# A change to a kernel

A Trainium2 kernel in raw Bass. Each change is traced through the code before it is run; then its result is given, and at the end why.

## The inputs

From the reference program:

~~~python
kernel_name = 'mk_gnn_resnorm_d1_gnn_r8_119b18'
_drawn_inputs = setup_inputs
def setup_inputs(seed: int=0):
    np.random.seed(seed)
    _w = jnp.asarray
    def _rec_inputs():
        import jax
        import jax.numpy as jnp
        _gk = jax.random.key(seed)
        x = -0.0003713 + 1 * jax.random.normal(jax.random.fold_in(_gk, 1), (12500, 128), jnp.float32)
        _s = jax.random.randint(jax.random.fold_in(_gk, 2), (100000,), 0, 12500, jnp.int32)
        _d = jax.random.randint(jax.random.fold_in(_gk, 3), (100000,), 0, 12500, jnp.int32)
        _loop = jnp.arange(12500, dtype=jnp.int32)
        src = jnp.concatenate([_s, _d, _loop])
        dst = jnp.concatenate([_d, _s, _loop])
        _o = jnp.argsort(dst, stable=True)
        src = src[_o]
        dst = dst[_o]
        edge_type_8 = jax.random.randint(jax.random.fold_in(_gk, 12), (212500,), 0, 8, jnp.int32)
        return (x, src, dst, edge_type_8)
    x, src, dst, edge_type_8 = _rec_inputs()
    def _L0_gnn_setup():
        import jax, jax.numpy as jnp
        import numpy as np
        N_NODES = 12500
        N_EDGES = 75000
        HID = 128
        N_ETYPES = 8
        key = jax.random.key(seed)
        ks = jax.random.split(key, 10)
        s = 1.0 / np.sqrt(HID)
        return {'h': jax.random.normal(ks[0], (N_NODES, HID), dtype=jnp.float32), 'edge_index': jax.random.randint(ks[1], (2, N_EDGES), 0, N_NODES, dtype=jnp.int64), 'edge_type': jax.random.randint(ks[2], (N_EDGES,), 0, N_ETYPES, dtype=jnp.int64), 'message_W': jax.random.uniform(ks[3], (N_ETYPES, HID, HID), jnp.float32, -s, s), 'message_b': jax.random.uniform(ks[4], (N_ETYPES, HID), jnp.float32, -s, s), 'gru_w_ih': jax.random.uniform(ks[5], (3 * HID, HID), jnp.float32, -s, s), 'gru_w_hh': jax.random.uniform(ks[6], (3 * HID, HID), jnp.float32, -s, s), 'gru_b_ih': jax.random.uniform(ks[7], (3 * HID,), jnp.float32, -s, s), 'gru_b_hh': jax.random.uniform(ks[8], (3 * HID,), jnp.float32, -s, s)}
    _L0_gnn_all = _L0_gnn_setup()
    _L0_gnn_in = {k: v for k, v in _L0_gnn_all.items() if k in ('message_W', 'message_b', 'gru_w_ih', 'gru_w_hh', 'gru_b_ih', 'gru_b_hh')}
    del _L0_gnn_all
    return {'x': x, 'src': src, 'dst': dst, 'edge_type_8': edge_type_8, 'L0_gnn_message_W': _L0_gnn_in['message_W'], 'L0_gnn_message_b': _L0_gnn_in['message_b'], 'L0_gnn_gru_w_ih': _L0_gnn_in['gru_w_ih'], 'L0_gnn_gru_w_hh': _L0_gnn_in['gru_w_hh'], 'L0_gnn_gru_b_ih': _L0_gnn_in['gru_b_ih'], 'L0_gnn_gru_b_hh': _L0_gnn_in['gru_b_hh']}
def setup_inputs(seed=0):
    import zlib
    import numpy as np
    out = dict(_drawn_inputs(seed))
    spreads = {}
    factors = {'L0_gnn_gru_b_ih': 4.308, 'L0_gnn_gru_b_hh': 5.666}
    for name, (base, spread) in spreads.items():
        noise = np.random.default_rng([zlib.crc32(name.encode()), seed]).standard_normal(out[name].shape)
        drawn = base * np.exp(spread * noise) if base else spread * noise
        out[name] = jnp.asarray(drawn.astype(out[name].dtype))
    for name, factor in factors.items():
        out[name] = (out[name] * factor).astype(out[name].dtype)
    return out
~~~

## The kernel

This version passes the check below. Parts that the changes do not touch are left out, as marked.

~~~python
from contextlib import ExitStack
import concourse.bass as bass
from concourse import mybir
P = 128
F32 = mybir.dt.float32
BF16 = mybir.dt.bfloat16
I32 = mybir.dt.int32
ALU = mybir.AluOpType
ACT = mybir.ActivationFunctionType
AX = mybir.AxisListType.X
EPS = 1e-5
NEWTON = 3
def gnn_kernel(nc, x, src, dst, etype, w_msg, b_msg, w_ih, w_hh, b_ih, b_hh, out):
    ds = bass.ds
    NODES, HID = x.shape
    EDGES = src.shape[0]
    TYPES = w_msg.shape[0]
    TILES = -(-EDGES // P)
    NODE_TILES = -(-NODES // P)
    ROUND = -(-TILES // NODE_TILES)
    GROUPS = (6, 6, 5)
    START = (0, 6, 12)
    SPAN = 16
    CODES = SPAN * TYPES
    WINDOW = 64
    LAG = 2
    LAST = TILES - (NODE_TILES - 1) * ROUND
    LAST_GROUPS = 2
    assert sum(GROUPS) == ROUND and LAST == GROUPS[0] + GROUPS[1] and HID == P
    BLOCKS = -(-TILES // P)
    FULL = EDGES // P - (BLOCKS - 1) * P
    REST = EDGES % P
    COLS = BLOCKS * P
    PAD_ROW = NODES + P
    ACC_ROWS = (NODE_TILES + 1) * P
    NODE_LAST = NODES - (NODE_TILES - 1) * P
    GATE = 3 * HID
    assert PAD_ROW < ACC_ROWS and NODES - 1 + WINDOW <= ACC_ROWS
    LOTS = (0, 18 * P, 34 * P, 60 * P, ACC_ROWS)
    N_MESSAGES_ZERO = 4
    PARTS = 3
    acc = nc.dram_tensor("message_rows", (ACC_ROWS, HID), F32, kind="Internal").ap()
    ctx = ExitStack()
    with ctx:
        def sb(name, shape, dt=F32):
            return ctx.enter_context(nc.sbuf_tensor(name, shape, dt))
        def pb(name):
            return ctx.enter_context(nc.psum_tensor(name, [P, 512], F32))
        def sem(name):
            return ctx.enter_context(nc.semaphore(name))
        dst_rows = sb("dst_rows", [P, BLOCKS, P], I32)
        src_rows = sb("src_rows", [P, BLOCKS, P], I32)
        type_rows = sb("type_rows", [P, BLOCKS, P], I32)
        src_f = sb("src_f", [P, BLOCKS, P])
        type_f = sb("type_f", [P, BLOCKS, P])
        rel_f = sb("rel_f", [P, BLOCKS, P])
        src_T = sb("src_T", [P, COLS])
        type_T = sb("type_T", [P, COLS])
        rel_T = sb("rel_T", [P, COLS])
        code_T = sb("code_T", [P, COLS])
        ROW = NODE_TILES * ROUND
        first_dst = sb("first_dst", [1, ROW], I32)
        offset = sb("offset", [1, ROW], I32)
        round_dst = sb("round_dst", [NODE_TILES, ROUND], I32)
        round_off = sb("round_off", [NODE_TILES, ROUND])
        round_rise = sb("round_rise", [NODE_TILES, ROUND])
        bound = sb("bound", [1, NODE_TILES], I32)
        ahead = sb("ahead", [1, NODE_TILES])
        seam = sb("seam", [1, NODE_TILES])
        extremes = sb("extremes", [P, 10])
        bad = sb("bad", [P, 10])
        bad_sum = sb("bad_sum", [1, 1])
        fits = sb("fits", [1, 1], I32)
        ident = sb("ident", [P, P])
        ones = sb("ones", [P, P])
        row0 = sb("row0", [P, P])
        earlier = sb("earlier", [P, P])
        iota_i = sb("iota_i", [P, CODES], I32)
        iota_f = sb("iota_f", [P, CODES])
        spare_i = sb("spare_i", [P, 1], I32)
        spare_f = sb("spare_f", [P, 1])
        w_type = sb("w_type", [P, TYPES, HID])
        b_type = sb("b_type", [P, HID])
        b_wide = sb("b_wide", [P, TYPES * HID])
        w_ih_rows = sb("w_ih_rows", [P, 3, HID])
        w_hh_rows = sb("w_hh_rows", [P, 3, HID])
        w_ih_T = sb("w_ih_T", [P, GATE])
        w_hh_T = sb("w_hh_T", [P, GATE])
        bi_row = sb("bi_row", [1, GATE])
        bh_row = sb("bh_row", [1, GATE])
        gate_bias = sb("gate_bias", [1, 512])
        bias_rest = sb("bias_rest", [1, 512])
        bias_part = [sb(f"bias_part{n}", [1, 512], BF16) for n in range(PARTS)]
        bias_parts = sb("bias_parts", [P, 512], BF16)
        rows012 = sb("rows012", [P, P], BF16)
        zeros_f = sb("zeros_f", [P, 512])
        idx = sb("idx", [P, ROUND], I32)
        rows = sb("rows", [P, ROUND, HID])
        node_mask = [sb(f"node_mask{c}", [P, n, SPAN], BF16) for c, n in enumerate(GROUPS)]
        type_mask = [sb(f"type_mask{c}", [P, n, P], BF16) for c, n in enumerate(GROUPS)]
        onehot = [sb(f"onehot{c}", [P, n, CODES]) for c, n in enumerate(GROUPS)]
        sums = sb("sums", [P, TYPES, 3, WINDOW])
        counts = sb("counts", [P, 3, WINDOW])
        messages_T = sb("messages_T", [P, ACC_ROWS])
        def pair(name, cols, dt=F32):
            return [sb(f"{name}{s}", [P, cols], dt) for s in range(2)]
        x_next = pair("x_next", HID)
        x_tile = [sb("x_tile0", [P, HID]), x_next[1]]
        x_T = pair("x_T", P)
        messages = pair("messages", P)
        out_tile = pair("out_tile", HID)
        t_y = pair("t_y", HID)
        rz = pair("rz", 2 * HID)
        t_rh = pair("t_rh", HID)
# ... lines 115 to 121 left out
        var_eps = pair("var_eps", 1)
        half_bits = pair("half_bits", 1, I32)
        root_a = pair("root_a", 1)
        root_b = pair("root_b", 1)
        rstd = pair("rstd", 1)
        g_dst_T = src_f[:, :, :].rearrange("p b e -> p (b e)")
        g_square = [onehot[0][:, k, :] for k in range(GROUPS[0])]
        g_idx = sb("g_idx", [P, 1], I32)
        g_col = sb("g_col", [P, 1])
        g_wide = g_square[0]
        g_types = sb("g_types", [P, TYPES])
        g_rows = sb("g_rows", [P, HID])
        g_rows_T = g_square[1]
# ... lines 135 to 138 left out
        g_rise = sb("g_rise", [P, 1])
        g_row = sb("g_row", [P, 1], I32)
        g_msg = g_square[4]
        g_sum = g_square[5]
        g_acc = sb("g_acc", [P, HID])
        agg = [pb(f"agg{c}") for c in range(3)]
        cnt = pb("cnt")
        codes = pb("codes")
        msg = pb("msg")
        gates = [pb("gates"), agg[2]]
        xt = [pb("xt"), cnt]
        filled = sem("filled")
        dst_in = sem("dst_in")
# ... lines 152 to 163 left out
        bias_in = sem("bias_in")
        banks_zero = sem("banks_zero")
        messages_zero = sem("messages_zero")
        offset_ready = sem("offset_ready")
        rel_ready = sem("rel_ready")
        codes_ready = sem("codes_ready")
        code_T_ready = sem("code_T_ready")
        src_f_ready = sem("src_f_ready")
        type_f_ready = sem("type_f_ready")
        turned = sem("turned")
        turned_copied = sem("turned_copied")
        bad_ready = sem("bad_ready")
        bad_summed = sem("bad_summed")
        fits_ready = sem("fits_ready")
        gathered = [sem(f"gathered{k}") for k in range(ROUND)]
        idx_ready = [sem(f"idx_ready{c}") for c in range(3)]
        node_mask_ready = [sem(f"node_mask_ready{c}") for c in range(3)]
        type_mask_ready = [sem(f"type_mask_ready{c}") for c in range(3)]
        onehot_ready = [sem(f"onehot_ready{c}") for c in range(3)]
        tiles_done = [sem(f"tiles_done{c}") for c in range(3)]
        sums_read = [sem(f"sums_read{c}") for c in range(3)]
        sums_copied = [sem(f"sums_copied{c}") for c in range(3)]
        counts_read = sem("counts_read")
        counts_copied = sem("counts_copied")
        applied = sem("applied")
        window_added = [sem(f"window_added{c}") for c in range(2)]
        added = sem("added")
        x_in = sem("x_in")
        last_x_in = sem("last_x_in")
        x_kept = sem("x_kept")
        xt_ready = sem("xt_ready")
        xt_copied = sem("xt_copied")
# ... lines 196 to 229 left out
        TURNS = [(a, b0, min(4, BLOCKS - b0)) for a in range(3) for b0 in range(0, BLOCKS, 4)]
        PAIR = (NODE_TILES - 2, NODE_TILES - 1)
        assert LAG == len(PAIR)
        N_FILLED = 5
        N_CONSTS = 6
        N_ZEROED = 6
        def load_flag(engine):
            engine.wait_ge(fits_ready, 1)
            return nc.values_load(fits[0:1, 0:1], engines=[engine.engine], min_val=0, max_val=1,
                                  skip_runtime_bounds_check_because="it is a product of comparisons")
        def groups_of(last):
            return range(LAST_GROUPS if last else 3)
        def of(j):
            return int(isinstance(j, int) and j == NODE_TILES - 1)
        def since(r, first):
            return not isinstance(r, int) or r >= first
        def each_round(engine, body):
            for r in range(LAG + 2):
                body(r, False)
            with engine.Fori(LAG + 2, NODE_TILES - 2) as r:
                body(r, False)
            body(NODE_TILES - 2, False)
            body(NODE_TILES - 1, True)
        def each_node_tile(engine, body):
            body(0)
            with engine.Fori(1, NODE_TILES) as j:
                body(j)
        def wait_used(engine, semaphore, count):
            if not (isinstance(count, int) and count == 0):
                engine.wait_ge(semaphore, count)
        @block.sync
        def _(sp):
            def load_rows(tile, values, done):
                whole = (BLOCKS - 1) * P * P
                sp.dma_start(tile[:, 1:BLOCKS - 1, :],
                             values[P * P:whole].rearrange("(b p e) -> p b e", p=P, e=P)).then_inc(done, 16)
                sp.dma_start(tile[0:FULL, BLOCKS - 1, :],
                             values[whole:whole + FULL * P].rearrange("(p e) -> p e", e=P)).then_inc(done, 16)
                sp.dma_start(tile[FULL:FULL + 1, BLOCKS - 1, 0:REST],
                             values[EDGES - REST:EDGES].rearrange("(p e) -> p e", p=1)).then_inc(done, 16)
# ... lines 270 to 279 left out
            sp.dma_start(w_type[:, :, :], w_msg.rearrange("t h d -> h t d")).then_inc(weights_in, 16)
            sp.dma_start(b_type[0:TYPES, :], b_msg).then_inc(weights_in, 16)
            sp.dma_start(b_wide[0:1, :], b_msg.rearrange("(o t) d -> o (t d)", o=1)).then_inc(weights_in, 16)
            sp.dma_start(bi_row[0:1, :], b_ih.rearrange("(o n) -> o n", o=1)).then_inc(weights_in, 16)
            sp.dma_start(bh_row[0:1, :], b_hh.rearrange("(o n) -> o n", o=1)).then_inc(weights_in, 16)
            def load_x(j, n=P, own=False):
                wait_used(sp, x_kept, 0 if own else j)
                sp.dma_start(x_next[own][0:n, :], x[ds(j * P, n), :]).then_inc(last_x_in if own else x_in, 16)
            def store_out(j, n=P, own=False):
                sp.wait_ge(out_ready, j + 1)
                sp.dma_start(out[ds(j * P, n), :], out_tile[own][0:n, :]).then_inc(out_stored, 16)
            def node_tiles(own):
                load_x(0)
                sp.wait_ge(bias_split, 1)
                for n in range(PARTS):
                    sp.dma_start(bias_parts[n:n + 1, :], bias_part[n][0:1, :]).then_inc(bias_in, 16)
                with sp.Fori(0, NODE_TILES - 3) as j:
                    load_x(j + 1)
                    store_out(j)
# ... lines 299 to 301 left out
                store_out(NODE_TILES - 3)
                if not own:
                    load_x(NODE_TILES - 1, NODE_LAST, own)
                store_out(NODE_TILES - 2)
                store_out(NODE_TILES - 1, NODE_LAST, own)
                sp.wait_ge(out_stored, 16 * NODE_TILES)
            flag = load_flag(sp)
            with sp.If(flag):
                node_tiles(own=True)
            with sp.Else():
                sp.wait_ge(g_added, 16 * (TILES + 1))
                def load_acc(j):
                    wait_used(sp, g_acc_copied, j)
                    sp.dma_start(g_acc[:, :], acc[ds(j * P, P), :]).then_inc(g_acc_in, 16)
                each_node_tile(sp, load_acc)
                node_tiles(own=False)
        @block.gpsimd
        def _(pool):
            nc.gpsimd.memset(ident[:], 0.0).then_inc(consts, 1)
            nc.gpsimd.memset(ones[:], 1.0).then_inc(consts, 1)
            nc.gpsimd.iota(iota_i[:], pattern=[[1, CODES]], base=0, channel_multiplier=0).then_inc(consts, 1)
            nc.gpsimd.iota(bound[:], pattern=[[P, NODE_TILES]], base=-P * (LAG - 1),
                           channel_multiplier=0).then_inc(consts, 1)
            nc.gpsimd.iota(spare_i[:], pattern=[[0, 1]], base=NODES, channel_multiplier=1).then_inc(consts, 1)
            pool.wait_ge(consts, 5)
            nc.gpsimd.affine_select(out=ident[:], in_=ident[:], compare_op=ALU.not_equal, fill=1.0, base=0,
                                    pattern=[[-1, P]], channel_multiplier=1)
            nc.gpsimd.affine_select(out=earlier[:], in_=ones[:], compare_op=ALU.is_gt, fill=0.0, base=0,
                                    pattern=[[-1, P]], channel_multiplier=1).then_inc(consts, 1)
            def gather_group(due, c):
                pool.wait_ge(idx_ready[c], due)
                for k in range(START[c], START[c] + GROUPS[c]):
                    nc.gpsimd.indirect_dma_start(
                        out=rows[:, k, :], out_offset=None, in_=x[:, :],
                        in_offset=bass.IndirectOffsetOnAxis(ap=idx[:, k:k + 1], axis=0),
                    ).then_inc(gathered[k], 16)
            nc.gpsimd.memset(messages_T[:, LOTS[0]:LOTS[1]], 0.0).then_inc(messages_zero, 1)
            for c in range(3):
                gather_group(1, c)
            flag = load_flag(pool)
            with pool.If(flag):
                with pool.Fori(2, NODE_TILES) as due:
                    for c in range(3):
                        pool.wait_ge(fits_ready, 1)
                        gather_group(due, c)
                for c in groups_of(last=True):
                    gather_group(NODE_TILES, c)
            with pool.Else():
                pool.wait_ge(messages_zero, N_MESSAGES_ZERO)
                nc.gpsimd.dma_start(acc.rearrange("(p r) d -> p (r d)", p=P), messages_T[:, :]).then_inc(g_added, 16)
                pool.wait_ge(g_added, 16)
                with pool.Fori(1, TILES + 1) as due:
                    pool.wait_ge(fits_ready, 1)
                    pool.wait_ge(g_idx_ready, due)
                    nc.gpsimd.indirect_dma_start(
                        out=g_rows[:, :], out_offset=None, in_=x[:, :],
                        in_offset=bass.IndirectOffsetOnAxis(ap=g_idx[:, 0:1], axis=0),
                    ).then_inc(g_gathered, 16)
                    pool.wait_ge(fits_ready, 1)
                    pool.wait_ge(g_sum_copied, due)
                    nc.gpsimd.indirect_dma_start(
                        out=acc[:, :], out_offset=bass.IndirectOffsetOnAxis(ap=g_row[:, 0:1], axis=0),
                        in_=g_sum[:, :], in_offset=None, compute_op=ALU.add,
                    ).then_inc(g_added, 16)
                    pool.wait_ge(g_added, (due + 1) * 16)
        @block.scalar
        def _(act):
            act.wait_ge(src0_in, 16)
            nc.scalar.activation(src_f[:, 0, :], src_rows[:, 0, :], ACT.Copy).then_inc(src0_f_ready, 1)
            act.wait_ge(src0_turned, 1)
            for c in range(3):
                nc.scalar.activation(idx[:, START[c]:START[c] + GROUPS[c]], xt[0][:, START[c]:START[c] + GROUPS[c]],
                                     ACT.Copy).then_inc(idx_ready[c], 1)
            act.wait_ge(filled, N_FILLED)
            with nc.allow_non_contiguous_dma(reason="the first dst of every edge tile, once"):
                act.dma_start(first_dst[0:1, 0:TILES],
                              dst[0:EDGES:P].rearrange("(p e) -> p e", p=1)).then_inc(first_in, 16)
                lot = (NODE_TILES - 2) * ROUND * P
                act.dma_start(round_dst[0:NODE_TILES - 2, :],
                              dst[0:lot:P].rearrange("(i k) -> i k", k=ROUND)).then_inc(first_in, 16)
                act.dma_start(round_dst[NODE_TILES - 2:NODE_TILES - 1, :],
                              dst[lot:lot + ROUND * P:P].rearrange("(i k) -> i k", i=1)).then_inc(first_in, 16)
                act.dma_start(round_dst[NODE_TILES - 1:NODE_TILES, 0:LAST],
                              dst[lot + ROUND * P:EDGES:P].rearrange("(i k) -> i k", i=1)).then_inc(first_in, 16)
            act.wait_ge(src_in, 48)
            nc.scalar.activation(src_f[:, 1:BLOCKS, :], src_rows[:, 1:BLOCKS, :], ACT.Copy).then_inc(src_f_ready, 1)
            def next_indices(r, c):
                a = r * ROUND + START[c]
                nc.scalar.activation(idx[:, START[c]:START[c] + GROUPS[c]], src_T[:, ds(a, GROUPS[c])],
                                     ACT.Copy).then_inc(idx_ready[c], 1)
            def copy_turned(first, last):
                for n in range(first, last):
                    a, b0, nb = TURNS[n]
                    act.wait_ge(turned, n + 1)
                    nc.scalar.activation((src_T, rel_T, type_T)[a][:, b0 * P:(b0 + nb) * P],
                                         agg[n % 3][:, 0:nb * P], ACT.Copy).then_inc(turned_copied, 1)
            per_index = len(TURNS) // 3
            copy_turned(0, per_index)
            act.wait_ge(type_in, 64)
            nc.scalar.activation(type_f[:, :, :], type_rows[:, :, :], ACT.Copy).then_inc(type_f_ready, 1)
            copy_turned(per_index, len(TURNS))
            act.wait_ge(turned, len(TURNS) + 2)
            nc.scalar.activation(w_ih_T[:, :], gates[0][:, 0:GATE], ACT.Copy).then_inc(turned_copied, 1)
            nc.scalar.activation(w_hh_T[:, :], msg[:, 0:GATE], ACT.Copy).then_inc(turned_copied, 1)
            act.wait_ge(zeroed, 1)
            nc.scalar.activation(messages_T[:, LOTS[2]:LOTS[3]].rearrange("p (n w) -> p n w", w=P),
                                 zeros_f[:, 0:P].unsqueeze(1).broadcast_to([P, (LOTS[3] - LOTS[2]) // P, P]),
                                 ACT.Copy).then_inc(messages_zero, 1)
            def zero_sums(c):
                return nc.scalar.activation(agg[c][:, :], zeros_f[:, :], ACT.Copy)
            def zero_counts():
                return nc.scalar.activation(cnt[:, 0:3 * WINDOW], zeros_f[:, 0:3 * WINDOW], ACT.Copy)
            def copy_sums(r, c):
                act.wait_ge(tiles_done[c], r + 1)
                wait_used(act, applied, r)
                nc.scalar.activation(sums[:, :, c, :],
                                     agg[c][:, :].rearrange("p (n t) -> p t n", t=TYPES), ACT.Copy).then_inc(sums_read[c], 1)
                act.wait_ge(sums_read[c], r + 1)
                zero_sums(c).then_inc(sums_copied[c], 1)
            def copy_counts(r):
                nc.scalar.activation(counts[:, :, :], cnt[:, 0:3 * WINDOW].rearrange("p (c n) -> p c n", c=3),
                                     ACT.Copy).then_inc(counts_read, 1)
                act.wait_ge(counts_read, r + 1)
                zero_counts().then_inc(counts_copied, 1)
            def finish_copies(j, nodes_added):
                s = of(j)
                act.wait_ge(xt_ready, j + 1)
                if not s:
                    wait_used(act, gates_ready, j)
                nc.scalar.activation(x_T[s][:, :], xt[s][:, 0:P], ACT.Copy).then_inc(xt_copied, 1)
                act.wait_ge(*nodes_added)
                nc.scalar.activation(messages[s][:, :], messages_T[:, ds(j * P, P)], ACT.Copy).then_inc(messages_copied, 1)
            def keep_x(j):
                wait_used(act, out_ready, j)
                nc.scalar.activation(x_tile[0][:, :], x_next[0][:, :], ACT.Copy).then_inc(x_kept, 1)
            def finish_rz(j):
                s = of(j)
                act.wait_ge(gates_ready, j + 1)
                nc.scalar.activation(rz[s][:, :], gates[s][:, 0:2 * HID], ACT.Sigmoid).then_inc(rz_ready, 1)
            def finish_n(j):
                s = of(j)
                act.wait_ge(pre_ready, j + 1)
                nc.scalar.activation(t_n[s][:, :], t_pre[s][:, :], ACT.Tanh).then_inc(n_ready, 1)
            def finish(j, nodes_added):
                finish_copies(j, nodes_added)
                keep_x(j)
                finish_rz(j)
                finish_n(j)
            def round_(r, last):
                def more(c):
                    return not last and (c < LAST_GROUPS or not isinstance(r, int) or r + 1 < NODE_TILES - 1)
                for c in groups_of(last):
                    copy_sums(r, c)
                    if more(c):
                        next_indices(r + 1, c)
                    if c == 0 and since(r, LAG + 1):
                        finish_rz(r - LAG - 1)
                    if c == 1 and since(r, LAG + 1):
                        finish_n(r - LAG - 1)
                    if c == 1 and since(r, LAG):
                        finish_copies(r - LAG, (added, r))
                        keep_x(r - LAG)
                copy_counts(r)
            flag = load_flag(act)
            with act.If(flag):
                act.wait_ge(turned_copied, len(TURNS))
                for c in range(3):
                    zero_sums(c)
                zero_counts().then_inc(banks_zero, 1)
                each_round(act, round_)
# ... lines 472 to 478 left out
                for j in PAIR:
                    finish_n(j)
            with act.Else():
                for n in range(4):
                    nb = min(4, BLOCKS - 4 * n)
                    act.wait_ge(g_turned, n + 1)
                    nc.scalar.activation(g_dst_T[:, n * 512:n * 512 + nb * P], agg[n % 3][:, 0:nb * P],
                                         ACT.Copy).then_inc(g_turned_copied, 1)
                with act.Fori(0, TILES) as i:
                    act.wait_ge(g_xt_ready, i + 1)
                    nc.scalar.activation(g_rows_T[:, :], agg[0][:, 0:P], ACT.Copy).then_inc(g_xt_copied, 1)
                    act.wait_ge(g_sum_ready, i + 1)
                    nc.scalar.activation(g_sum[:, :], msg[:, 0:HID], ACT.Copy).then_inc(g_sum_copied, 1)
                with act.Fori(0, NODE_TILES) as j:
                    act.wait_ge(g_acc_turned, j + 1)
                    nc.scalar.activation(messages_T[:, ds(j * P, P)], agg[0][:, 0:P], ACT.Copy).then_inc(g_acc_copied, 1)
                each_node_tile(act, lambda j: finish(j, (g_acc_copied, NODE_TILES)))
        @block.vector
        def _(dve):
            steps = [0]
            def step(ins):
                steps[0] += 1
                ins.then_inc(prep, 1)
                dve.wait_ge(prep, steps[0])
# ... lines 503 to 519 left out
            nc.vector.memset(x_next[1][:, :], 0.0).then_inc(zeroed, 1)
            nc.vector.memset(messages_T[:, LOTS[1]:LOTS[2]], 0.0).then_inc(messages_zero, 1)
            def check_spans():
                dve.wait_ge(dst_in, 64)
                nc.vector.tensor_tensor(rel_f[:, :, :], dst_rows[:, :, :],
                                        dst_rows[:, :, 0:1].broadcast_to([P, BLOCKS, P]), ALU.subtract).then_inc(rel_ready, 1)
                dve.wait_ge(rel_ready, 1)
                b = BLOCKS - 1
                for a, op in enumerate((ALU.max, ALU.min)):
                    nc.vector.tensor_reduce(extremes[:, 3 * a:3 * a + 1],
                                            rel_f[:, 0:b, :].rearrange("p b e -> p (b e)"), AX, op)
                    nc.vector.tensor_reduce(extremes[0:FULL + 1, 3 * a + 1:3 * a + 2], rel_f[0:FULL + 1, b, 0:REST], AX, op)
                    last = nc.vector.tensor_reduce(extremes[0:FULL, 3 * a + 2:3 * a + 3], rel_f[0:FULL, b, REST:P], AX, op)
                step(last)
                nc.vector.tensor_scalar(bad[:, 0:3], extremes[:, 0:3], float(SPAN - 1), None, ALU.is_gt)
                nc.vector.tensor_scalar(bad[:, 3:6], extremes[:, 3:6], 0.0, None, ALU.is_lt)
            def check_tiles():
                dve.wait_ge(first_in, 4 * 16)
                dve.wait_ge(consts, N_CONSTS)
                first = first_dst[0:1, :].rearrange("p (i k) -> p i k", k=ROUND)
                for c, n in enumerate(GROUPS):
                    a = START[c]
                    nc.vector.tensor_tensor(round_off[:, a:a + n], round_dst[:, a:a + n],
                                            round_dst[:, a:a + 1].broadcast_to([NODE_TILES, n]), ALU.subtract)
                nc.vector.tensor_tensor(round_rise[:, 0:ROUND - 1], round_dst[:, 1:ROUND], round_dst[:, 0:ROUND - 1], ALU.subtract)
                nc.vector.tensor_tensor(seam[0:1, 0:NODE_TILES - 1], first[:, 1:NODE_TILES, 0],
                                        first[:, 0:NODE_TILES - 1, ROUND - 1], ALU.subtract)
                step(nc.vector.tensor_tensor(ahead[0:1, :], first[:, :, 0], bound[0:1, :], ALU.subtract))
                nc.vector.tensor_reduce(extremes[0:NODE_TILES, 6:7], round_off[:, :], AX, ALU.max)
                nc.vector.tensor_reduce(extremes[0:NODE_TILES, 7:8], round_rise[:, 0:ROUND - 1], AX, ALU.min)
                nc.vector.tensor_reduce(extremes[0:1, 8:9], seam[0:1, 0:NODE_TILES - 1], AX, ALU.min)
                step(nc.vector.tensor_reduce(extremes[0:1, 9:10], ahead[0:1, :], AX, ALU.min))
                nc.vector.tensor_scalar(bad[:, 6:7], extremes[:, 6:7], float(WINDOW - SPAN), None, ALU.is_gt)
                nc.vector.tensor_scalar(bad[:, 7:10], extremes[:, 7:10], 0.0, None, ALU.is_lt).then_inc(bad_ready, 1)
            def decide():
                dve.wait_ge(bad_summed, 1)
                step(nc.vector.tensor_reduce(bad_sum[0:1, 0:1], cnt[0:1, 0:10], AX, ALU.add))
                nc.vector.tensor_scalar(fits[0:1, 0:1], bad_sum[0:1, 0:1], 0.5, None, ALU.is_lt).then_inc(fits_ready, 1)
            def make_offsets():
                first = first_dst[0:1, :].rearrange("p (i k) -> p i k", k=ROUND)
                off = offset[0:1, :].rearrange("p (i k) -> p i k", k=ROUND)
                for a, n in zip(START, GROUPS):
                    last = nc.vector.tensor_tensor(off[:, :, a:a + n], first[:, :, a:a + n],
                                                   first[:, :, a:a + 1].broadcast_to([1, NODE_TILES, n]), ALU.subtract)
                last.then_inc(offset_ready, 1)
            def zero_last_lot():
                nc.vector.memset(messages_T[:, LOTS[3]:LOTS[4]], 0.0).then_inc(messages_zero, 1)
            def split_bias():
                done = [0]
                def bias_step(ins):
                    done[0] += 1
                    ins.then_inc(bias_steps, 1)
                    dve.wait_ge(bias_steps, done[0])
# ... lines 573 to 586 left out
            step(nc.vector.tensor_copy(spare_f[:, :], spare_i[:, :]))
            nc.vector.tensor_copy(codes[:, 0:CODES], iota_f[:, :]).then_inc(codes_ready, 1)
            def masks(r, c):
                n, a = GROUPS[c], r * ROUND + START[c]
# ... lines 591 to 615 left out
            def newton_start(j, step):
                s = of(j)
                if step == 0:
                    return nc.vector.tensor_scalar(var_eps[s][:, :], mean_var[s][:, 1:2], EPS, None, ALU.add)
                if step == 1:
                    return nc.vector.tensor_scalar(half_bits[s][:, :], var_eps[s][:, :].bitcast(I32), 1, None,
                                                   ALU.logical_shift_right)
                return nc.vector.tensor_scalar(rstd[s][:, :].bitcast(I32), half_bits[s][:, :], -1.0, float(0x5F3759DF),
                                               ALU.mult, ALU.add)
            def newton_step(j, step):
                s = of(j)
                if step == 0:
                    return nc.vector.scalar_tensor_tensor(out=root_a[s][:, :], in0=rstd[s][:, :], scalar=rstd[s][:, 0:1],
                                                          in1=var_eps[s][:, :], op0=ALU.mult, op1=ALU.mult)
                if step == 1:
                    return nc.vector.tensor_scalar(root_b[s][:, :], root_a[s][:, :], -0.5, 1.5, ALU.mult, ALU.add)
                return nc.vector.tensor_tensor(rstd[s][:, :], rstd[s][:, :], root_b[s][:, :], ALU.mult)
            def inverse_root(js):
                for n in range(3 + 3 * NEWTON):
                    for j in js:
                        if n > 0:
                            dve.wait_ge(root_step[n - 1], j + 1)
                        (newton_start if n < 3 else newton_step)(j, n % 3).then_inc(root_step[n], 1)
            def finish_pre(*js):
                for j in js:
                    s = of(j)
                    dve.wait_ge(rz_ready, j + 1)
                    nc.vector.tensor_tensor(t_rh[s][:, :], rz[s][:, 0:HID], gates[s][:, 3 * HID:4 * HID],
                                            ALU.mult).then_inc(rh_ready, 1)
                for j in js:
                    s = of(j)
                    dve.wait_ge(rh_ready, j + 1)
                    nc.vector.tensor_tensor(t_pre[s][:, :], t_rh[s][:, :], gates[s][:, 2 * HID:3 * HID],
                                            ALU.add).then_inc(pre_ready, 1)
# ... lines 650 to 684 left out
            def finish(j):
                finish_pre(j)
                finish_out(j)
            def round_(r, last):
                if not since(r, 1):
                    masks(r + 1, 0)
                    return
                masks(r, 1)
                if since(r, LAG + 1):
                    finish_pre(r - LAG - 1)
                if not last:
                    masks(r, 2)
                add_messages(r - 1)
                if since(r, LAG + 1):
                    finish_out(r - LAG - 1)
                if not last:
                    masks(r + 1, 0)
                if not since(r, 2):
                    split_bias()
            flag = load_flag(dve)
            with dve.If(flag):
# ... lines 706 to 713 left out
                zero_last_lot()
                dve.wait_ge(messages_zero, N_MESSAGES_ZERO)
                each_round(dve, round_)
                finish_pre(NODE_TILES - LAG - 1)
# ... lines 718 to 721 left out
            with dve.Else():
# ... lines 723 to 727 left out
                STEPS = 6 + TYPES
                with dve.Fori(0, TILES) as i:
                    done = [0]
                    def g(ins):
                        done[0] += 1
                        ins.then_inc(g_step, 1)
                        dve.wait_ge(g_step, i * STEPS + done[0])
                    dve.wait_ge(g_added, (i + 1) * 16)
                    nc.vector.tensor_copy(g_idx[:, :], src_T[:, ds(i, 1)]).then_inc(g_idx_ready, 1)
                    g(nc.vector.tensor_copy(g_col[:, :], g_dst_T[:, ds(i, 1)]))
                    nc.vector.tensor_copy(g_wide[:, :], g_col[:, 0:1].broadcast_to([P, P])).then_inc(g_wide_ready, 1)
# ... lines 739 to 750 left out
                    for t in range(1, TYPES):
                        bank = agg[2] if t < 4 else cnt
                        ins = nc.vector.scalar_tensor_tensor(
                            out=g_msg[:, :], in0=bank[:, t % 4 * HID:(t % 4 + 1) * HID], scalar=g_types[:, t:t + 1],
                            in1=g_msg[:, :], op0=ALU.mult, op1=ALU.add)
                        if t < TYPES - 1:
                            g(ins)
                    ins.then_inc(g_step, 1)
# ... lines 759 to 761 left out
                each_node_tile(dve, finish)
        @block.tensor
        def _(pe):
            pe.wait_ge(consts, N_CONSTS)
            pe.wait_ge(src0_f_ready, 1)
            nc.tensor.transpose(xt[0][:, 0:P], src_f[:, 0, :], ident[:, :]).then_inc(src0_turned, 1)
            for n, (a, b0, nb) in enumerate(TURNS):
                if n >= 3:
                    pe.wait_ge(turned_copied, n - 2)
                pe.wait_ge((src_f_ready, rel_ready, type_f_ready)[a], 1)
                for b in range(nb):
                    last = nc.tensor.transpose(agg[n % 3][:, b * P:(b + 1) * P],
                                               (src_f, rel_f, type_f)[a][:, b0 + b, :], ident[:, :])
                last.then_inc(turned, 1)
                if n == 3:
                    pe.wait_ge(bad_ready, 1)
                    nc.tensor.matmul(cnt[:, 0:10], ones[:, :], bad[:, :], start=True, stop=True).then_inc(bad_summed, 1)
            pe.wait_ge(weights_in, 7 * 16)
            for bank, w in ((gates[0], w_ih_rows), (msg, w_hh_rows)):
                for a in range(3):
                    last = nc.tensor.transpose(bank[:, a * P:(a + 1) * P], w[:, a, :], ident[:, :])
                last.then_inc(turned, 1)
            pe.wait_ge(turned_copied, len(TURNS) + 2)
            pe.wait_ge(zeroed, N_ZEROED)
            pe.wait_ge(offset_ready, 1)
            def sum_tiles(r, c):
                n, a = GROUPS[c], r * ROUND + START[c]
                _, offs = nc.values_load_multi_w_load_instructions(
                    offset[0:1, ds(a, n)], engines=[pe.engine], min_val=0, max_val=WINDOW - SPAN,
                    skip_runtime_bounds_check_because="checked on the chip before this path is taken")
                if isinstance(r, int) and r == 0:
                    pe.wait_ge(banks_zero, 1)
                else:
                    pe.wait_ge(sums_copied[c], r)
                    pe.wait_ge(counts_copied, r)
                pe.wait_ge(node_mask_ready[c], r + 1)
                pe.wait_ge(type_mask_ready[c], r + 1)
                for k in range(n):
                    nc.tensor.matmul(cnt[:, ds(offs[k] + c * WINDOW, SPAN)], type_mask[c][:, k, :], node_mask[c][:, k, :],
                                     start=False, stop=True, skip_group_check=True)
                pe.wait_ge(onehot_ready[c], r + 1)
                for k in range(n):
                    pe.wait_ge(gathered[START[c] + k], (r + 1) * 16)
                    last = nc.tensor.matmul(agg[c][:, ds(offs[k] * TYPES, CODES)], rows[:, START[c] + k, :],
                                            onehot[c][:, k, :], start=False, stop=True, skip_group_check=True)
                last.then_inc(tiles_done[c], 1)
            def apply_weights(r, groups=3):
                pe.wait_ge(sums_copied[groups - 1], r + 1)
                pe.wait_ge(counts_copied, r + 1)
                wait_used(pe, added, r)
                out_cols = msg[:, 0:groups * WINDOW]
                nc.tensor.matmul(out_cols, b_type[:, :], counts[:, 0:groups, :].rearrange("p c n -> p (c n)"),
                                 start=True, stop=False)
                for t in range(TYPES):
                    last = nc.tensor.matmul(out_cols, w_type[:, t, :], sums[:, t, 0:groups, :].rearrange("p c n -> p (c n)"),
                                            start=False, stop=t == TYPES - 1)
                last.then_inc(applied, 1)
            def turn_x(j):
                s = of(j)
                if s:
                    pe.wait_ge(last_x_in, 16)
                else:
                    pe.wait_ge(x_in, (j + 1) * 16)
                    wait_used(pe, xt_copied, j)
                nc.tensor.transpose(xt[s][:, 0:P], x_next[s][:, :], ident[:, :]).then_inc(xt_ready, 1)
            def make_gates(j):
                s = of(j)
                if not s:
                    wait_used(pe, pre_ready, j)
                if isinstance(j, int) and j == 0:
                    pe.wait_ge(bias_in, PARTS * 16)
                out_cols = gates[s]
                nc.tensor.matmul(out_cols[:, :], rows012[:, :], bias_parts[:, :], start=True, stop=False)
                pe.wait_ge(xt_copied, j + 1)
                nc.tensor.matmul(out_cols[:, 0:2 * HID], x_T[s][:, :], w_hh_T[:, 0:2 * HID], start=False, stop=False)
                nc.tensor.matmul(out_cols[:, 3 * HID:4 * HID], x_T[s][:, :], w_hh_T[:, 2 * HID:GATE], start=False, stop=False)
                pe.wait_ge(messages_copied, j + 1)
                nc.tensor.matmul(out_cols[:, 0:GATE], messages[s][:, :], w_ih_T[:, :], start=False, stop=True).then_inc(gates_ready, 1)
            def finish(j):
                turn_x(j)
                make_gates(j)
            def round_(r, last):
                if since(r, 1):
                    apply_weights(r - 1)
                if since(r, LAG):
                    turn_x(r - LAG)
                sum_tiles(r, 0)
                sum_tiles(r, 1)
                if not last:
                    sum_tiles(r, 2)
                if since(r, LAG):
                    make_gates(r - LAG)
            flag = load_flag(pe)
# ... lines 855 to 861 left out
            with pe.Else():
# ... lines 863 to 870 left out
                with pe.Fori(0, TILES) as i:
                    pe.wait_ge(g_wide_ready, i + 1)
                    nc.tensor.transpose(agg[1][:, 0:P], g_wide[:, :], ident[:, :])
                    pe.wait_ge(g_gathered, (i + 1) * 16)
                    nc.tensor.transpose(agg[0][:, 0:P], g_rows[:, :], ident[:, :]).then_inc(g_xt_ready, 1)
                    pe.wait_ge(g_xt_copied, i + 1)
                    for h, bank in enumerate((agg[2], cnt)):
# ... lines 878 to 883 left out
                    pe.wait_ge(g_msg_ready, i + 1)
                    nc.tensor.matmul(msg[:, 0:HID], g_same[:, :], g_msg[:, :], start=True, stop=True).then_inc(g_sum_ready, 1)
                def turn_acc(j):
                    pe.wait_ge(g_acc_in, (j + 1) * 16)
                    wait_used(pe, g_acc_copied, j)
                    nc.tensor.transpose(agg[0][:, 0:P], g_acc[:, :], ident[:, :]).then_inc(g_acc_turned, 1)
                each_node_tile(pe, turn_acc)
                pe.wait_ge(g_acc_copied, NODE_TILES)
                each_node_tile(pe, finish)
_INS = ['x', 'src', 'dst', 'edge_type_8', 'L0_gnn_message_W', 'L0_gnn_message_b', 'L0_gnn_gru_w_ih',
        'L0_gnn_gru_w_hh', 'L0_gnn_gru_b_ih', 'L0_gnn_gru_b_hh']
def kernel(**inputs):
# ... lines 896 to 901 left out
    for name in _INS:
        a = _np.ascontiguousarray(inputs[name])
        arrays[f"in_{name}_dram"] = a
        args.append(nc.dram_tensor(f"in_{name}_dram", a.shape, _mybir.dt.from_np(a.dtype), kind="ExternalInput").ap())
    args.append(nc.dram_tensor("out_dram", arrays["in_x_dram"].shape, _mybir.dt.float32, kind="ExternalOutput").ap())
# ... lines 907 to 910 left out
~~~

## The check

Each version is built for the chip and then run in the instruction-level simulator with its race detector on. The run must end, and the outputs must be finite and agree with the reference within bounds. A version can fail by a data race, a semaphore race, a deadlock, NaN or inf, wrong values, a read of memory that it has not written, or a refusal by the build. The simulator fills memory that was never written with NaN and refuses most reads of bytes that still belong to an earlier tile.

## Change 1, to the kernel above

~~~diff
--- before.py
+++ after.py
@@ -57,7 +57,7 @@
         src_T = sb("src_T", [P, COLS])
         type_T = sb("type_T", [P, COLS])
         rel_T = sb("rel_T", [P, COLS])
-        code_T = sb("code_T", [P, COLS])
+        code_T = type_f[:, :, :].rearrange("p b e -> p (b e)")
         ROW = NODE_TILES * ROUND
         first_dst = sb("first_dst", [1, ROW], I32)
         offset = sb("offset", [1, ROW], I32)
@@ -96,6 +96,8 @@
         zeros_f = sb("zeros_f", [P, 512])
         idx = sb("idx", [P, ROUND], I32)
         rows = sb("rows", [P, ROUND, HID])
+        idx_second = sb("idx_second", [P, ROUND], I32)
+        rows_second = sb("rows_second", [P, ROUND, HID])
         node_mask = [sb(f"node_mask{c}", [P, n, SPAN], BF16) for c, n in enumerate(GROUPS)]
         type_mask = [sb(f"type_mask{c}", [P, n, P], BF16) for c, n in enumerate(GROUPS)]
         onehot = [sb(f"onehot{c}", [P, n, CODES]) for c, n in enumerate(GROUPS)]
@@ -176,7 +178,9 @@
         bad_summed = sem("bad_summed")
         fits_ready = sem("fits_ready")
         gathered = [sem(f"gathered{k}") for k in range(ROUND)]
+        gathered_second = [sem(f"gathered_second{k}") for k in range(ROUND)]
         idx_ready = [sem(f"idx_ready{c}") for c in range(3)]
+        idx_second_ready = sem("idx_second_ready")
         node_mask_ready = [sem(f"node_mask_ready{c}") for c in range(3)]
         type_mask_ready = [sem(f"type_mask_ready{c}") for c in range(3)]
         onehot_ready = [sem(f"onehot_ready{c}") for c in range(3)]
@@ -335,17 +339,24 @@
                         out=rows[:, k, :], out_offset=None, in_=x[:, :],
                         in_offset=bass.IndirectOffsetOnAxis(ap=idx[:, k:k + 1], axis=0),
                     ).then_inc(gathered[k], 16)
-            nc.gpsimd.memset(messages_T[:, LOTS[0]:LOTS[1]], 0.0).then_inc(messages_zero, 1)
+            def gather_second_round():
+                pool.wait_ge(idx_second_ready, 1)
+                for k in range(ROUND):
+                    nc.gpsimd.indirect_dma_start(
+                        out=rows_second[:, k, :], out_offset=None, in_=x[:, :],
+                        in_offset=bass.IndirectOffsetOnAxis(ap=idx_second[:, k:k + 1], axis=0),
+                    ).then_inc(gathered_second[k], 16)
             for c in range(3):
                 gather_group(1, c)
+            gather_second_round()
             flag = load_flag(pool)
             with pool.If(flag):
-                with pool.Fori(2, NODE_TILES) as due:
+                with pool.Fori(2, NODE_TILES - 1) as due:
                     for c in range(3):
                         pool.wait_ge(fits_ready, 1)
                         gather_group(due, c)
                 for c in groups_of(last=True):
-                    gather_group(NODE_TILES, c)
+                    gather_group(NODE_TILES - 1, c)
             with pool.Else():
                 pool.wait_ge(messages_zero, N_MESSAGES_ZERO)
                 nc.gpsimd.dma_start(acc.rearrange("(p r) d -> p (r d)", p=P), messages_T[:, :]).then_inc(g_added, 16)
@@ -372,6 +383,7 @@
             for c in range(3):
                 nc.scalar.activation(idx[:, START[c]:START[c] + GROUPS[c]], xt[0][:, START[c]:START[c] + GROUPS[c]],
                                      ACT.Copy).then_inc(idx_ready[c], 1)
+            nc.scalar.activation(idx_second[:, :], xt[0][:, ROUND:2 * ROUND], ACT.Copy).then_inc(idx_second_ready, 1)
             act.wait_ge(filled, N_FILLED)
             with nc.allow_non_contiguous_dma(reason="the first dst of every edge tile, once"):
                 act.dma_start(first_dst[0:1, 0:TILES],
@@ -448,12 +460,13 @@
                 finish_rz(j)
                 finish_n(j)
             def round_(r, last):
+                follows = 2 if isinstance(r, int) and r == 0 else r + 1
                 def more(c):
-                    return not last and (c < LAST_GROUPS or not isinstance(r, int) or r + 1 < NODE_TILES - 1)
+                    return since(r, 2) and not last and (c < LAST_GROUPS or not isinstance(r, int) or r + 1 < NODE_TILES - 1)
                 for c in groups_of(last):
                     copy_sums(r, c)
-                    if more(c):
-                        next_indices(r + 1, c)
+                    if more(c) or follows == 2:
+                        next_indices(follows, c)
                     if c == 0 and since(r, LAG + 1):
                         finish_rz(r - LAG - 1)
                     if c == 1 and since(r, LAG + 1):
@@ -533,6 +546,7 @@
                 step(last)
                 nc.vector.tensor_scalar(bad[:, 0:3], extremes[:, 0:3], float(SPAN - 1), None, ALU.is_gt)
                 nc.vector.tensor_scalar(bad[:, 3:6], extremes[:, 3:6], 0.0, None, ALU.is_lt)
+                nc.vector.memset(messages_T[:, LOTS[0]:LOTS[1]], 0.0).then_inc(messages_zero, 1)
             def check_tiles():
                 dve.wait_ge(first_in, 4 * 16)
                 dve.wait_ge(consts, N_CONSTS)
@@ -800,9 +814,16 @@
                     nc.tensor.matmul(cnt[:, ds(offs[k] + c * WINDOW, SPAN)], type_mask[c][:, k, :], node_mask[c][:, k, :],
                                      start=False, stop=True, skip_group_check=True)
                 pe.wait_ge(onehot_ready[c], r + 1)
+                second = isinstance(r, int) and r == 1
                 for k in range(n):
-                    pe.wait_ge(gathered[START[c] + k], (r + 1) * 16)
-                    last = nc.tensor.matmul(agg[c][:, ds(offs[k] * TYPES, CODES)], rows[:, START[c] + k, :],
+                    if second:
+                        pe.wait_ge(gathered_second[START[c] + k], 16)
+                    elif not since(r, 1):
+                        pe.wait_ge(gathered[START[c] + k], 16)
+                    else:
+                        pe.wait_ge(gathered[START[c] + k], r * 16)
+                    last = nc.tensor.matmul(agg[c][:, ds(offs[k] * TYPES, CODES)],
+                                            (rows_second if second else rows)[:, START[c] + k, :],
                                             onehot[c][:, k, :], start=False, stop=True, skip_group_check=True)
                 last.then_inc(tiles_done[c], 1)
             def apply_weights(r, groups=3):
~~~

### Trace

1. The hunks in diff order.
 - `code_T` becomes a view of `type_f` in place of its own [128, 1664] buffer.
 - `idx_second` [128, 17] I32 and `rows_second` [128, 17, 128] F32 are added.
 - The semaphores `gathered_second[0..16]` and `idx_second_ready` are added.
 - Pool loses its memset of `messages_T[:, LOTS[0]:LOTS[1]]`, gains `gather_second_round`, and its loop runs `Fori(2, NODE_TILES - 1)` with a tail at `NODE_TILES - 1`.
 - ScalarE writes `idx_second` from `xt[0][:, ROUND:2 * ROUND]`.
 - ScalarE's `round_` gets `follows`, and the condition on `next_indices` changes.
 - VectorE's `check_spans` gains the moved memset.
 - TensorE's `sum_tiles` picks its gather semaphore and row buffer by round.

2. Numbers. TILES = 1661, NODE_TILES = 98, ROUND = 17, LAST = 12, BLOCKS = 13, COLS = 1664. `each_round` runs Python integers 0, 1, 2, 3, then a register loop over 4..95, then 96 and 97 (the last).

3. `code_T` over `type_f`. Both are 1664 fp32 columns, block b on columns 128b..128b+127. `type_f` is written by ScalarE (`type_f_ready`) and read by the TensorE transposes with a = 2. Could a code overwrite a block not yet turned? A code needs the `type_T` column, which `copy_turned` writes after `turned` covers the transpose of that same block. The lines that write `code_T` are left out. By data dependence, a code computed from valid `type_T` columns comes after the transposes that read those bytes. No printed line reads `type_f` later. No fault is shown.

4. Space. The growth is 8704 + 68 − 6656 = 2116 bytes per partition. The total cannot be formed, because lines 115 to 121 and 135 to 138 are left out. The printed buffers come to roughly 202 thousand bytes, so with the growth the missing lines have more than 8 thousand bytes below 208 KiB. No overflow is shown. The 18 new semaphores join about 120, against the 256 on the core, of which some are reserved.

5. `idx_second`. `xt[0]` is written by `nc.tensor.transpose(xt[0][:, 0:P], src_f[:, 0, :], ...)`, 128 columns, one per tile of block 0. Columns 17..33 are the tiles of round 1. ScalarE waits `src0_turned` before the group copies, and the new copy follows on the same queue. A PSUM read with an I32 result in SBUF is the form of the group copies. `idx_second_ready` is incremented once, and `gather_second_round` waits for 1. Each `gathered_second[k]` gets 16 once, which round 1 waits for. The first read of `rows_second` therefore follows its write.

6. The moved memset. `messages_zero` still gets four increments: `check_spans` (lot 0), the earlier VectorE memset (lot 1), ScalarE (lot 2) and `zero_last_lot` (lot 3). `N_MESSAGES_ZERO = 4` is met. The memset does not touch `bad` or `extremes`, and no wait is attached to the removed Pool instruction other than this count.

7. Pool's plan for `rows`. Due 1 is round 0. The loop covers due 2..96 and the tail is due 97 for groups 0 and 1. TensorE round 0 waits `gathered` for 16, and round r ≥ 2 waits for `r * 16`: round 2 for 32, round 3 for 48, round 97 for 1552. So due d must gather the rows of round d for d ≥ 2, and `idx_ready[c]` must reach d exactly when the indices of round d are in `idx`.

8. ScalarE's side, by trips, for group 0. The prologue brings `idx_ready[0]` to 1.
 - r = 0: `follows = 2`. `more` is false because `since(0, 2)` is false, but `follows == 2` holds. `next_indices(2, 0)` runs and the count becomes 2.
 - r = 1: `follows = 2 if isinstance(r, int) and r == 0 else r + 1` gives 1 + 1 = 2. `more` is false, since `since(1, 2)` is false. Does `if more(c) or follows == 2:` skip this round? It does not: the right side is true again. `next_indices(2, 0)` runs a second time and the count becomes 3.
 - r = 2: `more` is true, `next_indices(3, 0)`, count 4.
 - Register rounds: `more` is true first, so the comparison of an expression with 2 is not reached.
 - r = 96: `next_indices(97, c)` for c = 0, 1 only. r = 97: none.
 The total for group 0 is 98 increments, while Pool's last wait is for 97. One call is surplus, at r = 1.

9. Is the second write of `idx` ordered after Pool's reads for due 2? At r = 1 ScalarE waits `tiles_done[c] >= 2`. TensorE's round 1 gives that after `gathered_second`, `sums_copied`, `counts_copied`, the masks and the one-hot. None of these waits for `gathered[k] >= 32`. Pool's due 2 gather starts on `idx_ready[c] >= 2` and reads `idx[:, k:k + 1]`. Its completion is first awaited by TensorE in round 2, after the ScalarE write in question. In the version before, `tiles_done` of the preceding round implied the gather that used `idx`; here round 1 takes its rows from `rows_second` and that link is missing. The write and the reads on the other engine have no order between them. The bytes written are the same values, which does not make the accesses ordered.

10. What follows from the surplus count. Pool's due 3 waits `idx_ready[c] >= 3`, met by the duplicate of r = 1. It gathers into `rows[:, k, :]`, from indices of round 2, with nothing saying that TensorE's round 2 matmuls have read `rows`: round 2's `tiles_done` is not involved. That is a second unordered pair, a DMA write against a TensorE read.
 Two gathers can also be in flight on one `gathered[k]`, so the wait for 32 could be met by mixed increments. The Trainium skill's DMA page warns of exactly that when two DMAs in flight share one semaphore, and says two DMAs on the same queue are not ordered.
 If all this went unnoticed, round 3's wait for 48 could be met by the rows of round 2, and every later round could run one behind: finite but wrong values.

11. Deadlock? The counts are too high rather than too low, so every Pool and TensorE wait is still met.

12. Weighing. The surplus `next_indices(2, c)` at r = 1 is certain on the fast path. The first fault met is the rewrite of `idx` against the due 2 gather, followed by the due 3 gather over `rows` that round 2 still reads. A race on `gathered[k]` and wrong values come behind these. The forecast is a data race.

Verdict before the run: it fails with a data race (chance of passing: 3 in 100).

### Result

The version failed with a data race.

~~~text
RaceCondition: Single-core race (core 0)
WRITE(idx) without proper synchronization with prior op READ(idx) that updates gathered0 to 32, but this WRITE only waited on gathered0 >= 16.
Prior Instruction I-312 :  PL DMACopy out=[dt.float32@rows_set:[[2176, 128], [1, 128]]] in=[dt.float32@in_x_dram_set:[[128, 12500], [1, 128]], dt.int32@idx_set:[[17, 128], [1, 1]], R[Pool_last_index_310]] queue=qPoolDynamic mode=Copy oob_is_err=True cce_op=AluOpType.bypass single_packet=False ant_dge_precooked=False  update:S[gathered0]+=16
Current Instruction I-513 : ACT Activation out=[dt.int32@idx_set:[[17, 128], [1, 6]]] in=[dt.float32@src_T_set+34:[[1664, 128], [1, 6]], 0, 1, 0] func=ActivationFunctionType.Copy  update:S[idx_ready0]++1
~~~

## Trying a fix

Steps 8 and 9 found this. I-513 is the surplus `next_indices(2, 0)` at r = 1, writing `idx` from `src_T` offset 34 = 2 * 17. I-312 is Pool's due 2 gather, which takes `gathered0` to 32. Only the guard `follows == 2` needs limiting to round 0.

~~~diff
--- before.py
+++ after.py
@@ -466,5 +466,5 @@
                 for c in groups_of(last):
                     copy_sums(r, c)
-                    if more(c) or follows == 2:
+                    if more(c) or not since(r, 1):
                         next_indices(follows, c)
                     if c == 0 and since(r, LAG + 1):
~~~

Now r = 0 takes `idx_ready` to 2, r = 1 adds nothing, and r = 2 takes it to 3 after round 2 has waited for 32. Groups 0 and 1 end at 97 and group 2 at 96, which are Pool's last waits, so no deadlock arises. No buffer or semaphore is added. The remaining risk is a hidden fault, mainly the left-out lines that write `code_T` over `type_f`. Chance of passing: 92 in 100.

The patched version passed the check.

The run confirms that the patch cures the fault. Round 1 no longer writes `idx`, and no wait or overlap of the change is given up. The run also accepts the view of `type_f` and the space total, which the forecast had left open because they rest on left-out lines. No hunk was tested alone, and the patched version was not run on a chip.

## Why change 1 failed

The deciding rule, from the message: a write must be ordered after the completion of the earlier read, here, where ScalarE writes and a DMA that Pool issued reads, by a wait of its own or by a chain of waits. In the starting kernel `next_indices(r + 1, c)` followed a round that had waited for `gathered` at `(r + 1) * 16`, which covered the last reader of `idx`. The pair itself rewrites equal values, but the surplus `idx_ready` count frees Pool's due 3 gather to run with the indices of round 2, so that round 3's wait for 48 can be met by the rows of round 2, and Pool's due 4 gather can write `rows` while round 3 reads them. By the code a chip can get wrong rows too; not run.

The trace in hindsight. The forecast was right. Step 8 decided it, by evaluating `follows` at r = 1, and step 9 named the pair that the message reports. Step 3 rested on left-out lines for the writes of `code_T`, and step 4 on an incomplete total. The patched version keeps both edits, so the check accepts them. The faults of step 10 come from the same surplus count; with it gone, group 0 gets 1 + 1 + 95 = 97 increments and the patched version does not have them.

To carry over. When one round of a loop is moved to its own buffer and semaphore, run the trips on both sides of it by hand: count the increments of the shared index semaphore, and check that each rewrite of the index buffer still follows a wait on the gather that last read it.
